# Rescheduling of the first feed-forward group after the attention tail: weight-chunk placement, load order, timing of the later tiles' normalise-and-turn, and engine order around it

A Trainium2 kernel in raw Bass, reviewed for correctness before it was run.

## The reference

~~~python
import numpy as np
import jax
import jax.numpy as jnp
def _softmax(x, axis=-1):
    return jax.nn.softmax(x, axis=axis)
def _gelu(x):
    return jax.nn.gelu(x, approximate=True)
def _silu(x):
    return jax.nn.silu(x)
def _sigmoid(x):
    return jax.nn.sigmoid(x)
def _layernorm(x, axis=-1, eps=1e-05):
    m = jnp.mean(x, axis=axis, keepdims=True)
    v = jnp.var(x, axis=axis, keepdims=True)
    return (x - m) / jnp.sqrt(v + eps)
def _scatter_add(tgt, idx, src, axis=0):
    return tgt.at[idx].add(src)
def _segment_sum(src, seg, n):
    return jax.ops.segment_sum(src, seg, n)
kernel_name = 'mk_sandwich_d1_jaxref_r8_333c8b'
def setup_inputs(seed: int=0):
    np.random.seed(seed)
    _w = jnp.asarray
    def _L0_attn_setup():
        import jax, jax.numpy as jnp
        import numpy as np
        B, N, HID = (1, 256, 512)
        H, KVH, D, W = (32, 8, 128, 64)
        THETA = 10000.0
        GATE_NORM = 16.0
        def rope(x, pos):
            half = jnp.arange(D // 2, dtype=jnp.float32)
            inv = 1.0 / THETA ** (2.0 * half / D)
            fr = pos[:, None].astype(jnp.float32) * inv[None, :]
            emb = jnp.concatenate([fr, fr], axis=-1)
            cos, sin = (jnp.cos(emb)[None, None], jnp.sin(emb)[None, None])
            x1, x2 = jnp.split(x, 2, axis=-1)
            rot = jnp.concatenate([-x2, x1], axis=-1)
            return x * cos + rot * sin
        def gla_scan(q, k, v, g):
            qt, kt, vt, gt = (jnp.moveaxis(t, 2, 0) for t in (q, k, v, g))
            b, h = (q.shape[0], q.shape[1])
            S0 = jnp.zeros((b, h, D, D), jnp.float32)
            def step(S, x):
                q_t, k_t, v_t, g_t = x
                S = S * jnp.exp(g_t)[..., None] + k_t[..., None] * v_t[..., None, :]
                return (S, jnp.einsum('bhk,bhkv->bhv', q_t, S))
            _, o = jax.lax.scan(step, S0, (qt, kt, vt, gt))
            return jnp.moveaxis(o, 0, 2)
        def sliding_window_attn(q, k, v):
            b, h, n, d = q.shape
            nb = n // W
            qb = q.reshape(b, h, nb, W, d)
            def two_blocks(x):
                xb = x.reshape(b, h, nb, W, d)
                prev = jnp.concatenate([jnp.zeros_like(xb[:, :, :1]), xb[:, :, :-1]], axis=2)
                return jnp.concatenate([prev, xb], axis=3)
            kb, vb = (two_blocks(k), two_blocks(v))
            scores = jnp.einsum('bhnqd,bhnkd->bhnqk', qb, kb) / jnp.sqrt(jnp.float32(d))
            a = jnp.arange(W)[:, None]
            c = jnp.arange(2 * W)[None, :]
            rel = a + W - c
            base = (rel >= 0) & (rel <= W)
            blk = jnp.arange(nb)[:, None, None]
            keypos = (blk - 1) * W + c[None]
            mask = base[None] & (keypos >= 0)
            scores = jnp.where(mask[None, None], scores, -jnp.inf)
            p = jax.nn.softmax(scores, axis=-1)
            ob = jnp.einsum('bhnqk,bhnkd->bhnqd', p, vb)
            return ob.reshape(b, h, n, d)
        key = jax.random.key(seed)
        ks = jax.random.split(key, 5)
        s = 0.02
        return {'hidden_states': jax.random.normal(ks[0], (B, N, HID), jnp.float32), 'Wq': jax.random.normal(ks[1], (HID, H * D), jnp.float32) * s, 'Wk': jax.random.normal(ks[2], (HID, KVH * D), jnp.float32) * s, 'Wv': jax.random.normal(ks[3], (HID, KVH * D), jnp.float32) * s, 'Wo': jax.random.normal(ks[4], (H * D, HID), jnp.float32) * s}
    _L0_attn_in = _L0_attn_setup()
    def _L0_ffn_setup():
        import jax, jax.numpy as jnp
        import numpy as np
        NF4_CODE = jnp.array([-1.0, -0.6961928009986877, -0.5250730514526367, -0.39491748809814453, -0.28444138169288635, -0.18477343022823334, -0.09105003625154495, 0.0, 0.07958029955625534, 0.16093020141124725, 0.24611230194568634, 0.33791524171829224, 0.44070982933044434, 0.5626170039176941, 0.7229568362236023, 1.0], dtype=jnp.float32)
        BLOCKSIZE = 64
        def nf4_quant_dequant(w):
            shape = w.shape
            flat = w.reshape(-1, BLOCKSIZE)
            absmax = jnp.max(jnp.abs(flat), axis=1, keepdims=True)
            normalized = flat / jnp.where(absmax == 0, 1.0, absmax)
            bounds = (NF4_CODE[:-1] + NF4_CODE[1:]) * 0.5
            idx = jnp.searchsorted(bounds, normalized)
            return (NF4_CODE[idx] * absmax).reshape(shape)
        key = jax.random.key(seed)
        k1, k2, k3, kx = jax.random.split(key, 4)
        D, H = (512, 1376)
        scale = 0.02
        w1 = jax.random.normal(k1, (H, D), jnp.float32) * scale
        w2 = jax.random.normal(k2, (H, D), jnp.float32) * scale
        w3 = jax.random.normal(k3, (D, H), jnp.float32) * scale
        x = jax.random.normal(kx, (2, 256, D), jnp.float32)
        return {'x': x, 'w1': w1, 'w2': w2, 'w3': w3}
    _L0_ffn_in = _L0_ffn_setup()
    _d = {'L0_attn_hidden_states': _L0_attn_in['hidden_states'], 'L0_attn_Wq': _L0_attn_in['Wq'], 'L0_attn_Wk': _L0_attn_in['Wk'], 'L0_attn_Wv': _L0_attn_in['Wv'], 'L0_attn_Wo': _L0_attn_in['Wo'], 'L0_ffn_w1': _L0_ffn_in['w1'], 'L0_ffn_w2': _L0_ffn_in['w2'], 'L0_ffn_w3': _L0_ffn_in['w3']}
    _x0 = _d['L0_attn_hidden_states']
    _d['L0_attn_hidden_states'] = jax.random.normal(jax.random.fold_in(jax.random.key(seed), 1), (2, 1024, 512), dtype=_x0.dtype)
    del _x0
    return _d
def reference(L0_attn_hidden_states, L0_attn_Wq, L0_attn_Wk, L0_attn_Wv, L0_attn_Wo, L0_ffn_w1, L0_ffn_w2, L0_ffn_w3):
    def _L0_attn_ref(hidden_states, Wq, Wk, Wv, Wo):
        import jax, jax.numpy as jnp
        import numpy as np
        B, N, HID = (1, 256, 512)
        H, KVH, D, W = (32, 8, 128, 64)
        THETA = 10000.0
        GATE_NORM = 16.0
        def rope(x, pos):
            half = jnp.arange(D // 2, dtype=jnp.float32)
            inv = 1.0 / THETA ** (2.0 * half / D)
            fr = pos[:, None].astype(jnp.float32) * inv[None, :]
            emb = jnp.concatenate([fr, fr], axis=-1)
            cos, sin = (jnp.cos(emb)[None, None], jnp.sin(emb)[None, None])
            x1, x2 = jnp.split(x, 2, axis=-1)
            rot = jnp.concatenate([-x2, x1], axis=-1)
            return x * cos + rot * sin
        def gla_scan(q, k, v, g):
            qt, kt, vt, gt = (jnp.moveaxis(t, 2, 0) for t in (q, k, v, g))
            b, h = (q.shape[0], q.shape[1])
            S0 = jnp.zeros((b, h, D, D), jnp.float32)
            def step(S, x):
                q_t, k_t, v_t, g_t = x
                S = S * jnp.exp(g_t)[..., None] + k_t[..., None] * v_t[..., None, :]
                return (S, jnp.einsum('bhk,bhkv->bhv', q_t, S))
            _, o = jax.lax.scan(step, S0, (qt, kt, vt, gt))
            return jnp.moveaxis(o, 0, 2)
        def sliding_window_attn(q, k, v):
            b, h, n, d = q.shape
            nb = n // W
            qb = q.reshape(b, h, nb, W, d)
            def two_blocks(x):
                xb = x.reshape(b, h, nb, W, d)
                prev = jnp.concatenate([jnp.zeros_like(xb[:, :, :1]), xb[:, :, :-1]], axis=2)
                return jnp.concatenate([prev, xb], axis=3)
            kb, vb = (two_blocks(k), two_blocks(v))
            scores = jnp.einsum('bhnqd,bhnkd->bhnqk', qb, kb) / jnp.sqrt(jnp.float32(d))
            a = jnp.arange(W)[:, None]
            c = jnp.arange(2 * W)[None, :]
            rel = a + W - c
            base = (rel >= 0) & (rel <= W)
            blk = jnp.arange(nb)[:, None, None]
            keypos = (blk - 1) * W + c[None]
            mask = base[None] & (keypos >= 0)
            scores = jnp.where(mask[None, None], scores, -jnp.inf)
            p = jax.nn.softmax(scores, axis=-1)
            ob = jnp.einsum('bhnqk,bhnkd->bhnqd', p, vb)
            return ob.reshape(b, h, n, d)
        b, n, _ = hidden_states.shape
        grp = H // KVH
        q = hidden_states @ Wq
        k = hidden_states @ Wk
        v = hidden_states @ Wv
        g = k
        q = q.reshape(b, n, H, D).transpose(0, 2, 1, 3)
        k = k.reshape(b, n, KVH, D).transpose(0, 2, 1, 3)
        v = v.reshape(b, n, KVH, D).transpose(0, 2, 1, 3)
        g = g.reshape(b, n, KVH, D).transpose(0, 2, 1, 3)
        k = jnp.repeat(k, grp, axis=1)
        v = jnp.repeat(v, grp, axis=1)
        g = jnp.repeat(g, grp, axis=1)
        sq, sk, sv = (q, k, v)
        qs = jax.nn.softmax(q.astype(jnp.float32), axis=-1)
        ks_ = jax.nn.softmax(k.astype(jnp.float32), axis=-1)
        gs = jax.nn.log_sigmoid(g.astype(jnp.float32)) / GATE_NORM
        o_lin = gla_scan(qs, ks_, v.astype(jnp.float32), gs)
        pos = jnp.arange(n)
        sq = rope(sq, pos)
        sk = rope(sk, pos)
        y = sliding_window_attn(sq, sk, sv)
        o_ = 0.5 * y + 0.5 * o_lin
        o_ = o_.astype(jnp.bfloat16).astype(jnp.float32)
        o = o_.transpose(0, 2, 1, 3).reshape(b, n, H * D) @ Wo
        return o
    def _L0_ffn_ref(x, w1, w2, w3):
        import jax, jax.numpy as jnp
        import numpy as np
        NF4_CODE = jnp.array([-1.0, -0.6961928009986877, -0.5250730514526367, -0.39491748809814453, -0.28444138169288635, -0.18477343022823334, -0.09105003625154495, 0.0, 0.07958029955625534, 0.16093020141124725, 0.24611230194568634, 0.33791524171829224, 0.44070982933044434, 0.5626170039176941, 0.7229568362236023, 1.0], dtype=jnp.float32)
        BLOCKSIZE = 64
        def nf4_quant_dequant(w):
            shape = w.shape
            flat = w.reshape(-1, BLOCKSIZE)
            absmax = jnp.max(jnp.abs(flat), axis=1, keepdims=True)
            normalized = flat / jnp.where(absmax == 0, 1.0, absmax)
            bounds = (NF4_CODE[:-1] + NF4_CODE[1:]) * 0.5
            idx = jnp.searchsorted(bounds, normalized)
            return (NF4_CODE[idx] * absmax).reshape(shape)
        dq1 = nf4_quant_dequant(w1)
        dq2 = nf4_quant_dequant(w2)
        dq3 = nf4_quant_dequant(w3)
        gate = jnp.einsum('bsd,hd->bsh', x, dq1)
        up = jnp.einsum('bsd,hd->bsh', x, dq2)
        h = jax.nn.silu(gate) * up
        return jnp.einsum('bsh,dh->bsd', h, dq3)
    x = L0_attn_hidden_states
    x = x + _layernorm(_L0_attn_ref(_layernorm(x, axis=-1), L0_attn_Wq, L0_attn_Wk, L0_attn_Wv, L0_attn_Wo), axis=-1)
    x = x + _layernorm(_L0_ffn_ref(_layernorm(x, axis=-1), L0_ffn_w1, L0_ffn_w2, L0_ffn_w3), axis=-1)
    return x
_drawn_inputs = setup_inputs
def setup_inputs(seed=0):
    import zlib
    import numpy as np
    out = dict(_drawn_inputs(seed))
    spreads = {}
    factors = {}
    for name, (base, spread) in spreads.items():
        noise = np.random.default_rng([zlib.crc32(name.encode()), seed]).standard_normal(out[name].shape)
        drawn = base * np.exp(spread * noise) if base else spread * noise
        out[name] = jnp.asarray(drawn.astype(out[name].dtype))
    for name, factor in factors.items():
        out[name] = (out[name] * factor).astype(out[name].dtype)
    return out
~~~

## The kernel before

This version passed the check below.

Parts that the change does not touch are left out, as marked.

~~~python
from contextlib import ExitStack
import numpy as np
import concourse.bass as bass
from concourse import mybir
F32 = mybir.dt.float32
F16 = mybir.dt.float16
BF16 = mybir.dt.bfloat16
ALU = mybir.AluOpType
ACT = mybir.ActivationFunctionType
AX = mybir.AxisListType
P = 128
HID = 512
NC = HID // P
HEADS, KVH = 32, 8
GRP = HEADS // KVH
BATCH, SEQ, WIN = 2, 1024, 64
TILES = BATCH * SEQ // P
TPB = SEQ // P
STEP = 4
TURNS = KVH * TILES
STEPS = TURNS // STEP
FFN = 1376
FC = (FFN + P - 1) // P
FLAST = FFN - (FC - 1) * P
QW = GRP * P
KVW = 2 * P
WW = QW + KVW + HID
WSCALE = 256.0
HSCALE = 16.0
ATT_SCALE = float(P) ** -0.5
EPS = 1e-5
MASKED = -1e30
ARENA_BASE = 16512
ARENA = 229368 - 16512 - 24
BLK = 64
# ... lines 36 to 40 left out
PEEL = 4
LATE = 28
NF4_STEPS = (range(0, 2), range(2, 6), range(6, 11), range(11, 15))
CODE = np.array([-1.0, -0.6961928009986877, -0.5250730514526367, -0.39491748809814453,
# ... lines 45 to 47 left out
BOUND = ((CODE[:-1] + CODE[1:]) * np.float32(0.5)).astype(np.float32)
DELTA = (CODE[1:] - CODE[:-1]).astype(np.float32)
# ... lines 50 to 84 left out
def layer(nc, x, wq, wk, wv, wo, wa, wb, cosc, sinc, winmask, causal, cumsum, identc, keepc, scales, dq, out):
# ... lines 86 to 91 left out
    with ExitStack() as whole:
        def sem(name):
            return whole.enter_context(nc.semaphore(name))
        whole.enter_context(nc.sbuf_tensor("arena", [P, ARENA // 4], F32))
# ... lines 96 to 99 left out
        def sb(name, shape, dt=F32):
# ... lines 101 to 103 left out
            assert top <= ARENA
            at[name] = off
            return place(name, shape, dt, off)
        at = {}
        bank = [whole.enter_context(nc.psum_tensor(f"bank{j}", [P, 512], F32)) for j in range(8)]
        xh = sb("xh", [P, NC, TILES, P], F16)
# ... lines 110 to 112 left out
        stats = {n: [sb(n + "_st", [P, TILES, 6]), sb(n + "_mv", [P, TILES, 2]), sb(n + "_sd", [P, TILES]),
                     sb(n + "_rs", [P, TILES]), sb(n + "_shift", [P, TILES])] for n in ("x", "att", "new")}
        yst = sb("yst", [P, STEP, 6])
        ymv = sb("ymv", [P, STEP, 2])
        ysd = sb("ysd", [P, STEP])
        yrs = sb("yrs", [P, STEP])
        ysh = sb("ysh", [P, STEP])
        wh = sb("wh", [P, 8, WW], F16)
        wl = sb("wl", [P, 8, WW], F16)
        xn = sb("xn", [P, STEP, HID])
        raw_qkv = sb("raw_qkv", [P, QW + KVW])
        raw_o = sb("raw_o", [P, HID])
        f_s = sb("f_s", [P, 8, NF4_PIECE])
        qs = sb("qs", [P, 2, 512])
        kc = sb("kc", [P, 2, P])
        ks = sb("ks", [P, 2, P])
        kabs = sb("kabs", [P, 2, P])
        ke = sb("ke", [P, 2, P])
        qc = sb("qc", [P, 2, 512])
        qe = sb("qe", [P, 2, 512])
        qrT = sb("qrT", [P, 2, 2, GRP, WIN])
        qtT = sb("qtT", [P, 2, 2, GRP, WIN])
        pr = sb("pr", [P, 2, 512])
# ... lines 136 to 167 left out
        ksum = sb("ksum", [P, 2, 1])
        rks = sb("rks", [P, 2, 1])
        qmx = sb("qmx", [P, 2, GRP])
        nqm = sb("nqm", [P, 2, GRP])
        qsum = sb("qsum", [P, 2, GRP])
        rq = sb("rq", [P, 2, GRP])
        pmx = sb("pmx", [P, 2, GRP])
        psm = sb("psm", [P, 2, GRP])
        rp = sb("rp", [P, 2, GRP])
        f_safe = sb("f_safe", [P, NF4_MAXIMA])
        PQ, PKV, X0, X1, SC, SM, PO, PW = bank
        kneg = PKV[:, 2 * P:3 * P]
        ked = SM[:, 0:P]
        su = SM[:, 0:P]
        stage = f_s[:].rearrange("p a n -> p (a n)")
        w_raw = [raw_qkv[:]] + [stage[:, 1536 + 768 * j:2304 + 768 * j] for j in range(NC - 1)]
        o_raw = [raw_o[:], pa[:, 0, :], pa[:, 1, :], qtT[:, 0].rearrange("p b h n -> p (b h n)")]
        xr = [place(f"xr{j}", [P, HID], F32, at["wh"] + 2048 * j if j < STEP else at["qc"] + 2048 * (j - STEP))
              for j in range(2 * STEP)]
        hh = place("hh", [P, 2, 512], F16, at["wh"] + 8192)
        hl = place("hl", [P, 2, 512], F16, at["wl"] + 8192)
        sg = place("sg", [P, 2, 512], F32, at["qs"])
        hf = place("hf", [P, 2, 512], F32, at["kc"])
        yo = place("yo", [P, STEP, HID], F32, at["cos"])
        w12_at = [at["raw_qkv"], at["wl"], at["wl"] + 4096, at["wh"] + 10240, at["wh"] + 14336, at["wl"] + 10240,
                  at["wl"] + 14336, at["qrT"], at["f_s"] + 8192, at["f_s"] + 12288, at["qc"]]
        w3_at = [at["pa"], at["pa"] + 2048, at["oT"], at["va"], at["vm"], at["qtT"], at["qtT"] + 2048, at["pr"],
                 at["pr"] + 2048, at["gh"], at["kt"]]
        w12 = [place(f"w12_{c}", [P, 2, 2, NC, P], F16, w12_at[c]) for c in range(FC)]
        w3 = [place(f"w3_{c}", [P, 2, HID], F16, w3_at[c]) for c in range(FC)]
        names = """q_done kv_done small_done qrT_done at_done sc_done pt_done u_done qsT_done ktT_done o_done
            wo_done v_ev ke_ev e1_ev l1_ev q_exp dec_ev krT_ev qrT_ev p_exp ktT_ev oT_ev
            kmx_d nkm_a kabs_ev kneg_d krope_d g_d gl_d rks_d kt_d qmx_d nqm_a qrope_d rq_d qt_d pmx_d
            rp_d pm_d pa_ev su_d em_d sr_d acc_d qrope_p krope_p qn_p pn_p
            wqk_sc wqk_hi wqk_lo wo_sc wo_hi wo_lo w0_hi raw_a raw_b consts z_id
            x_st x_mv x_var x_ln x_rs x_shift x_norm x_turned x_hi x_lo zeroed id_in
            f_blk_in f_in f_maxd f_safed f_recd f_rowd f_row_out f_rec_in f_abs_in f_nrmd f_sd f_ad f_dqd
            f_hid f_lod f_out""".split()
        s = {n: sem("s_" + n) for n in names}
        x_in = [sem(f"x_in{g}") for g in range(TILES // STEP)]
        w_raw_in = [sem(f"w_raw_in{j}") for j in range(NC)]
        o_raw_in = [sem(f"o_raw_in{j}") for j in range(NC)]
        r = {n: sem("res_" + n) for n in """att_st att_mv att_var att_ln att_sd att_rs att_shift new_st new_mv new_var new_ln new_sd new_rs new_shift
            z x1 xn turned high low""".split()}
        xr_in = [sem(f"res_in{j}") for j in range(2 * STEP)]
        f = {n: sem("ffn_" + n) for n in "gate up sg hf hh hl y yq st mv var sd rs shift z za o oa".split()}
        f_out = [sem(f"ffn_out{q}") for q in range(STEP)]
        part_columns = ((0, 256), (256, 512), (512, 768), (QW + KVW, WW))
        def part_of(job, part):
            lo, hi = part_columns[part]
            if part == 3:
                first = isinstance(job, int) and job < NC
                return (o_raw[job] if first else raw_o[:]), lo, hi, s["wo_sc"], s["wo_hi"], s["wo_lo"], job + 1
            return (raw_qkv[:, lo:hi], lo, hi, s["wqk_sc"], s["wqk_hi"], s["wqk_lo"], job * 3 + (part + 1))
        split_before = lambda part: 0 if part == 3 else 3 * NC
        x_bank = bank[0:4]
        acc = rows
        t_index = lambda t: t.i % (TILES // STEP)
        w12_in = [(x_in[c], 16) for c in range(3)] + [(m, 48) for m in w_raw_in] + [(m, 16) for m in o_raw_in]
        w3_in = [(x_in[3], 16), (s["consts"], 96), (s["id_in"], 16)] + w12_in[3:FC - 1] + [(s["raw_b"], (STEPS - NC) * 16)]
        together = lambda c: 3 <= c < FC - 1
        def x_tile_at(n):
            return n + 2 if n is not None and 2 <= n < TILES - 2 else None
        G, U, turn_bank, Y = bank[0], bank[1], bank[2:4], bank[4:8]
        LAST = TURNS - TILES
        width = lambda c: P if c < FC - 1 else FLAST
        TURN_FROM = STEP
        tiles_of = lambda c: range(STEP + 2 * (c - TURN_FROM), STEP + 2 * (c - TURN_FROM) + 2)
        early = [("x", t) for t in range(STEP)]
        EARLY_TURN = LAST + 9
        within = {c: [("x", t) for t in tiles_of(c - 1)] if c > TURN_FROM else [] for c in range(FC)}
        items = early + [item for c in range(FC) for item in within[c]]
        where = {item: n for n, item in enumerate(items)}
        def item_at(n):
            return early[n - EARLY_TURN] if n is not None and 0 <= n - EARLY_TURN < len(early) else None
        def shown(item):
            j = item[1]
            tb = PW if item in early else turn_bank[where[item] % 2]
            src = [xn[:, j % STEP, c * P:(c + 1) * P] for c in range(NC)]
            return src, tb[:].rearrange("p (c n) -> p c n", c=NC), xh[:, :, j, :], xl[:, :, j, :]
        def rows_of(g, q):
            return rows[:].rearrange("p (g q) n -> p g q n", q=STEP)[:, g, q, :]
        def after(eng, sm, per, g, n):
            v = g * per + n
            if isinstance(v, int) and v <= 0:
                return
            eng.wait_ge(sm, v)
        last_turn = Tile(STEPS - 1, STEP - 1)
        natural = lambda a: a.rearrange("p (n a) -> p a n", a=2)
        paired = lambda a: a.rearrange("p (a n) -> p a n", a=2)
        LATE_STEPS = {3: ((31, range(0, 4)),), 4: ((31, range(4, 9)),), 5: ((31, range(9, 14)),),
                      6: ((31, range(14, 15)), (32, range(0, 4))), 7: ((32, range(4, 9)),),
                      8: ((32, range(9, 14)),), 9: ((32, range(14, 15)),)}
        late_number = lambda j, k: 15 * (j - NF4_IN_TURNS) + k
        late_slot = lambda j, k: late_number(j, k) % 4
        block = whole.enter_context(nc.Block())
        @block.sync
        def _(sp):
# ... lines 266 to 272 left out
            def load_weights(c, k, job):
                sp.wait_ge(s["wqk_lo"], job * 3)
                sp.dma_start(raw_qkv[:, 0:QW], wq_v[c, k]).then_inc(s["raw_a"], 16)
                sp.dma_start(raw_qkv[:, QW:QW + P], wk_v[c, k]).then_inc(s["raw_a"], 16)
                sp.dma_start(raw_qkv[:, QW + P:], wv_v[c, k]).then_inc(s["raw_a"], 16)
                sp.wait_ge(s["wo_lo"], job)
                sp.dma_start(raw_o[:], wo_v[c, k]).then_inc(s["raw_b"], 16)
# ... lines 280 to 316 left out
            def nf4_transfers(j, mat, mat_next):
# ... lines 318 to 322 left out
                store_piece(j - 1)
            def load_residual(t):
                if t >= 2 * STEP:
                    sp.wait_ge(r["x1"], t - 2 * STEP + 1)
                sp.dma_start(xr[t % (2 * STEP)][:], x_rows[:, t, :]).then_inc(xr_in[t % (2 * STEP)], 16)
            def load_half(c, mat):
                sp.dma_start(w12[c][:, :, mat].rearrange("p l c n -> p l (c n)"), dq[piece_number(c, mat)])\
                    .then_inc(w12_in[c][0], 16)
            def load_w12(c):
                for mat in range(2):
                    load_half(c, mat)
# ... lines 334 to 357 left out
                    store_rows(1)
                    load_blocks(2)
                    load_piece(1)
                    load_reciprocals(1, 0)
                else:
                    nf4_transfers(c - NF4_FIRST, 0, 0)
            with sp.Fori(1, 5) as k:
                for c in range(NC):
                    load_weights(c, k + 1, k * NC + (NC + c))
                    nf4_transfers(k * NC + (c - NF4_FIRST), 0, 0)
            for i in range(5 * NC, LATE):
                load_weights(i % NC, i // NC + 1, i + NC)
                nf4_transfers(i - NF4_FIRST, chunk_of(i - NF4_FIRST)[1], chunk_of(i + 1 - NF4_FIRST)[1])
            for i in range(LATE, STEPS):
                nf4_transfers(i - NF4_FIRST, chunk_of(i - NF4_FIRST)[1], chunk_of(i + 1 - NF4_FIRST)[1])
                if i == LATE:
                    wait_tile(sp, s["wo_done"], Tile(LATE, 0).back(1))
                    sp.wait_ge(s["f_out"], 16 * 26)
                    for t in range(STEP):
                        load_residual(t)
                    for c in range(3):
                        load_w12(c)
            wait_tile(sp, s["o_done"], last_turn.back(1))
            load_w3(0)
            wait_tile(sp, s["o_done"], last_turn)
            load_w3(1)
            wait_tile(sp, s["wo_done"], last_turn)
            for t in range(STEP, 2 * STEP):
                load_residual(t)
            load_w12(3)
            load_w3(2)
            load_w3(3)
            load_w12(4)
            load_w3(4)
            load_maxima(31, 1)
            store_piece(30)
            sp.wait_ge(s["f_out"], 16 * 30)
            load_w12(5)
            load_w3(5)
            for t in range(2 * STEP, TILES):
                load_residual(t)
            store_rows(32)
            load_piece(32)
            load_reciprocals(32, 2)
            load_w12(6)
            load_w3(6)
            load_w12(7)
            load_w3(7)
            load_w3(8)
            sp.wait_ge(s["f_ad"], 14 * NF4_IN_TURNS)
            load_w12(8)
            load_w12(9)
            load_w3(9)
            sp.wait_ge(r["x1"], TILES - 2)
            sp.wait_ge(s["f_out"], 16 * 31)
            load_half(10, 0)
            load_maxima(32, 2)
            store_piece(31)
            sp.wait_ge(s["f_out"], 16 * 32)
# ... lines 417 to 431 left out
        def _(pool):
            nc.gpsimd.memset(vm[:], 0.0).then_inc(s["z_id"], 1)
            def rotate_q(t):
                r = t.p % 2
                wait_tile(pool, s["qrope_d"], t)
                nc.gpsimd.tensor_tensor(qc[:, r, :], qc[:, r, :], qs[:, r, :], ALU.add).then_inc(s["qrope_p"], 1)
            def rotate_k(t):
                r = t.p % 2
# ... lines 440 to 453 left out
            def split_low(job, part):
                src, lo, hi, _, high, low, n = part_of(job, part)
                pool.wait_ge(high, n - split_before(part))
                nc.gpsimd.tensor_tensor(wl[:, job % 8, lo:hi], src, wh[:, job % 8, lo:hi], ALU.subtract).then_inc(low, 1)
            def add_step(j, k, first, step):
                pool.wait_ge(s["f_sd"], j * 15 + (k + 1))
                if k == 1:
                    if not (isinstance(j, int) and j == 0):
                        pool.wait_ge(s["f_dqd"], j)
                    nc.gpsimd.tensor_tensor(f_acc[:], f_s[:, first, :], f_s[:, step, :], ALU.add).then_inc(s["f_ad"], 1)
                elif k > 1:
                    pool.wait_ge(s["f_ad"], j * 14 + (k - 1))
                    nc.gpsimd.tensor_tensor(f_acc[:], f_acc[:], f_s[:, step, :], ALU.add).then_inc(s["f_ad"], 1)
            def nf4_add(t):
                if isinstance(t.i, int) and t.i < NF4_FIRST:
# ... lines 469 to 497 left out
            turns(pool, turn)
            rotate_q(last_turn)
            softmax_q(last_turn)
            softmax_p(last_turn)
            nf4_add(last_turn)
            def low_hidden(g, c):
                n = width(c)
# ... lines 505 to 524 left out
        def _(act):
# ... lines 526 to 556 left out
            def decays(t):
                r = t.p % 2
                wait_tile(act, s["small_done"], t)
                nc.scalar.activation(krT[:, 1 - r, :], SM[:, 260:260 + WIN], ACT.Copy)
                wait_tile(act, s["sc_done"], t, 1)
                nc.scalar.activation(krT[:, 2 + r, :], SM[:, 260 + WIN:260 + P], ACT.Copy).then_inc(s["krT_ev"], 1)
                wait_tile(act, s["qt_d"], t, 2)
# ... lines 564 to 566 left out
            def copy_qrT(t):
                wait_tile(act, s["qrT_done"], t)
                wait_tile(act, s["sc_done"], t, 2)
                nc.scalar.activation(qrT[:, t.p % 2].rearrange("p b h n -> p h b n"),
                                     X0[:].rearrange("p (h b n) -> p h b n", h=GRP, b=2), ACT.Copy)\
# ... lines 572 to 590 left out
            def split_high(i, job, part):
# ... lines 592 to 603 left out
                act.wait_ge(scaled, n - split_before(part))
                nc.scalar.activation(wh[:, job % 8, lo:hi], src, ACT.Copy).then_inc(high, 1)
            def copy_o(t):
                wait_tile(act, s["o_done"], t)
# ... lines 608 to 621 left out
            def normalise(kind, t):
                act.wait_ge(r[kind + "_shift"], t + 1 if t < STEP else STEP + 1)
                if kind == "new":
                    if t < STEP:
                        act.wait_ge(s["x_turned"], TILES)
                    else:
                        act.wait_ge(r["turned"], where[("x", t - STEP)] + 1)
                nc.scalar.activation(xn[:, t % STEP, :] if kind == "new" else rows[:, t, :], rows[:, t, :],
                                     ACT.Identity, scale=stats[kind][3][:, t:t + 1],
                                     bias=stats[kind][4][:, t:t + 1]).then_inc(r["xn" if kind == "new" else "z"], 1)
            def inverse_deviation(kind, var, ln, rs, ts, n):
                act.wait_ge(var, n)
# ... lines 634 to 652 left out
            def turn(t):
# ... lines 654 to 664 left out
                if n is not None and 0 <= n - LAST - 7 < STEP:
                    tile_deviation("new", n - LAST - 7)
                k_exps(t)
                if n == 0:
# ... lines 669 to 686 left out
                if n is not None and 0 <= n - LAST - 8 < STEP:
                    normalise("new", n - LAST - 8)
                if l1.real():
                    copy_ktT(l1)
            def first_high(job):
                act.wait_ge(w_raw_in[job], 48)
                nc.scalar.activation(wh[:, job, 0:QW + KVW], w_raw[job], ACT.Copy, scale=WSCALE).then_inc(s["w0_hi"], 1)
            act.preload_act_table_set("natural_log_exp_and_others")
            first_high(0)
# ... lines 696 to 703 left out
            turns(act, turn)
            def silu(g, c):
                n = width(c)
                after(act, f["gate"], FC, g, c + 1)
# ... lines 708 to 714 left out
            def finish(g):
# ... lines 716 to 718 left out
                for q in range(1, STEP, 2):
                    after(act, f_out[q], 16, g, 0)
                    nc.scalar.activation(natural(yo[:, q, :]), paired(Y[q][:]), ACT.Identity, scale=yrs[:, q:q + 1],
                                         bias=ysh[:, q:q + 1]).then_inc(f["za"], 1)
            l1, l2, l3 = last_turn, last_turn.back(1), last_turn.back(2)
            copy_o(l3)
            q_exps(l1)
            decays(l1)
            copy_qrT(l1)
            copy_pa(l2)
            p_exps(l1)
            copy_ktT(l1)
            copy_o(l2)
            silu(0, 0)
            copy_pa(l1)
            high_hidden(0, 0)
            copy_o(l1)
            silu(0, 1)
            nf4_high(30)
            high_hidden(0, 1)
            later_deviation("att")
            for t in range(STEP, 2 * STEP):
                normalise("att", t)
            for c in range(2, FC):
                for item in within[c]:
                    high(item)
                silu(0, c)
                high_hidden(0, c)
                if c == 6:
                    nf4_high(31)
                if c == 9:
                    nf4_high(32)
                if c < TILES // STEP:
                    for t in range(c * STEP, (c + 1) * STEP):
                        normalise("att", t)
                if c >= TURN_FROM:
                    if c == TURN_FROM:
                        later_deviation("new")
                    for t in tiles_of(c):
                        if t < TILES:
                            normalise("new", t)
            finish(0)
            with act.Fori(1, TILES // STEP) as g:
                for c in range(FC):
                    silu(g, c)
                    high_hidden(g, c)
                finish(g)
        @block.vector
        def _(dve):
            nc.vector.memset(sr[:], 0.0).then_inc(s["sr_d"], 1)
            nc.vector.memset(krT[:], 0.0).then_inc(s["z_id"], 1)
            nc.vector.memset(f_col[:], 0.0).then_inc(s["z_id"], 1)
            cos_b = lambda t, n: cos[:, t.i % 2, t.p, :].unsqueeze(1).to_broadcast([P, n, P // 2])
            sin_b = lambda t, half, n: sin[:, t.i % 2, t.p, half, :].unsqueeze(1).to_broadcast([P, n, P // 2])
            def rope(t, src, n, dc, ds, done):
                s4 = src.rearrange("p (h a n) -> p h a n", h=n, a=2)
# ... lines 775 to 798 left out
            def use_q(t):
# ... lines 800 to 803 left out
                wait_tile(dve, s["qrT_done"], t, 2)
                rope(t, PQ[:], GRP, qc[:, r, :], qs[:, r, :], s["qrope_d"])
            def gla_k(t):
                r = t.p % 2
# ... lines 808 to 831 left out
            def p_max(t):
                r = t.p % 2
                wait_tile(dve, s["sc_done"], t)
                nc.vector.tensor_reduce(pmx[:, r, :], SC[:].rearrange("p (h n) -> p h n", h=GRP), AX.X, ALU.max,
                                        negate=True).then_inc(s["pmx_d"], 1)
# ... lines 837 to 841 left out
            def merge(t):
                wait_tile(dve, s["at_done"], t)
                wait_tile(dve, s["pn_p"], t)
                v = pr[:, t.p % 2, :]
                half = lambda a: a.rearrange("p (h n) -> p h n", h=GRP)[:, 0:2, 0:WIN]
                nc.vector.scalar_tensor_tensor(out=half(v), in0=half(X1[:]), scalar=0.0, in1=half(v),
                                               op0=ALU.max, op1=ALU.add)
# ... lines 849 to 897 left out
            def nf4(t):
# ... lines 899 to 903 left out
                for k in NF4_STEPS[t.p]:
                    if k >= 8:
                        dve.wait_ge(s["f_ad"], j * 14 + max(k - 8, 1))
                    elif not (isinstance(j, int) and j == 0):
                        dve.wait_ge(s["f_ad"], j * 14 - (6 - k if k < 7 else 0))
                    nc.vector.tensor_scalar(f_s[:, k % 8, :], f_nrm[:], float(BOUND[k]), float(DELTA[k]),
                                            ALU.is_gt, ALU.mult).then_inc(s["f_sd"], 1)
            def late_nf4(j, steps):
# ... lines 912 to 917 left out
            def nf4_end(j):
# ... lines 919 to 922 left out
                nc.vector.scalar_tensor_tensor(out=f_dq[:], in0=f_acc[:], scalar=float(CODE[0]), in1=f_absb[:],
                                               op0=ALU.add, op1=ALU.mult).then_inc(s["f_dqd"], 1)
            def nf4_low(j):
                dve.wait_ge(s["f_hid"], j + 1)
                nc.vector.scalar_tensor_tensor(out=f_w[:, 1, :], in0=f_dq[:], scalar=WSCALE, in1=f_w[:, 0, :],
                                               op0=ALU.mult, op1=ALU.subtract).then_inc(s["f_lod"], 1)
            def variance(kind, sst, smv, svar, tiles, eps):
                st, mv, sd = stats[kind][0:3]
                for t in tiles:
                    if kind == "new":
                        dve.wait_ge(r["x1"], t + 1)
                    nc.vector.bn_stats(st[:, t, :], rows[:, t, :]).then_inc(sst, 1)
# ... lines 935 to 948 left out
            def x_shift(g):
                shift("x", s["x_rs"], g + 1, slice(g * STEP, (g + 1) * STEP), s["x_shift"])
            def statistics(kind, tiles):
                variance(kind, r[kind + "_st"], r[kind + "_mv"], r[kind + "_var"], tiles,
                         EPS * WSCALE * WSCALE if kind == "att" else EPS)
# ... lines 954 to 968 left out
            def turn(t):
# ... lines 970 to 973 left out
                if t.p in (1, 2) and not (isinstance(t.i, int) and t.i <= NF4_FIRST):
                    (nf4_end if t.p == 1 else nf4_low)(t.i - (NF4_FIRST + 1))
                if l1.real():
                    gla_k(l1)
# ... lines 978 to 996 left out
                if n is not None and 0 <= n - LAST - 3 < STEP:
                    statistics("att", range(n - LAST - 3, n - LAST - 2))
                if n is not None and 0 <= n - LAST - 4 < STEP:
                    tile_shift("att", n - LAST - 4)
                if n is not None and 0 <= n - LAST - 6 < STEP:
                    statistics("new", range(n - LAST - 6, n - LAST - 5))
                if n is not None and 0 <= n - LAST - 7 < STEP:
                    tile_shift("new", n - LAST - 7)
                if l1.real():
                    p_sums(l1)
# ... lines 1007 to 1017 left out
            def first_low(job):
                dve.wait_ge(s["w0_hi"], job + 1)
                nc.vector.scalar_tensor_tensor(out=wl[:, job, 0:QW + KVW], in0=w_raw[job], scalar=WSCALE,
                                               in1=wh[:, job, 0:QW + KVW], op0=ALU.mult, op1=ALU.subtract)\
                    .then_inc(s["wqk_lo"], 3)
            x_statistics(0)
# ... lines 1024 to 1038 left out
            turns(dve, turn)
            def hidden(g, c):
                n = width(c)
                after(dve, f["sg"], FC, g, c + 1)
# ... lines 1043 to 1047 left out
            def finish(g):
# ... lines 1049 to 1064 left out
                after(dve, f["rs"], 1, g, 1)
                nc.vector.scalar_tensor_tensor(out=ysh[:, :], in0=ymv[:, :, 0], scalar=-1.0, in1=yrs[:, :],
                                               op0=ALU.mult, op1=ALU.mult).then_inc(f["shift"], 1)
                for n, q in enumerate(range(0, STEP, 2)):
                    after(dve, f_out[q], 16, g, 0)
                    nc.vector.tensor_scalar(natural(yo[:, q, :]), paired(Y[q][:]), ymv[:, q, 0:1], yrs[:, q:q + 1],
                                            ALU.subtract, ALU.mult).then_inc(f["z"], 1)
                for n, q in enumerate(range(0, STEP, 2)):
                    after(dve, f["z"], STEP // 2, g, n + 1)
                    nc.vector.tensor_tensor(yo[:, q, :], yo[:, q, :], rows_of(g, q), ALU.add).then_inc(f["o"], 1)
            later = lambda g: range(g * STEP, (g + 1) * STEP)
            l1, l2, l3 = last_turn, last_turn.back(1), last_turn.back(2)
            q_sums(l1)
            gla_k(l1)
            merge(l2)
            add_out(l3)
            state(l2)
            p_max(l1)
            p_sums(l1)
            gla_q(l1)
            merge(l1)
            add_out(l2)
            hidden(0, 0)
            nf4_end(30)
            add_out(l1)
            statistics("att", later(1))
            hidden(0, 1)
            nf4_low(30)
            statistics("att", later(2))
            statistics("att", later(3))
            later_shift("att")
            for c in range(2, FC):
                for item in within[c]:
                    low(item)
                if c == 10:
                    nf4_low(32)
                hidden(0, c)
                if c == 2:
                    nf4_blocks(32)
                    nf4_rows(32)
                    nf4_scaled(31)
                if c <= TILES // STEP:
                    statistics("new", later(c - 1))
                if c == TURN_FROM:
                    later_shift("new")
                for j, steps in LATE_STEPS.get(c, ()):
                    if j == 32 and steps[0] == 0:
                        dve.wait_ge(s["f_sd"], 15 * 32)
                        nf4_scaled(32)
                    late_nf4(j, steps)
                if c == 6:
                    nf4_end(31)
                if c == 7:
                    nf4_low(31)
                if c == 9:
                    nf4_end(32)
            finish(0)
            with dve.Fori(1, TILES // STEP) as g:
                for c in range(FC):
                    hidden(g, c)
                finish(g)
        @block.tensor
        def _(pe):
            slot = lambda t: (t.i // NC) % 2 * NC
            def turn_x(t, tb):
                pe.wait_ge(s["x_norm"], t + 1)
                for c in range(NC):
# ... lines 1132 to 1143 left out
            def turn_q(t):
# ... lines 1145 to 1147 left out
                for h in range(GRP):
                    last = nc.tensor.transpose(X0[:, h * P:(h + 1) * P], qc[:, r, h * P:(h + 1) * P], ident[:])
                last.then_inc(s["qrT_done"], 1)
            def gla_scores(t):
# ... lines 1152 to 1154 left out
                wait_tile(pe, s["pa_ev"], t, 1)
                half = lambda a: a.rearrange("p (h n) -> p h n", h=GRP)[:, 0:2, 0:WIN]
                nc.tensor.matmul(half(X1[:]), identb[:], half(cau[:]), start=True, stop=False)
                nc.tensor.matmul(X1[:, 2 * P:], identb[:], cau[:, 2 * P:], start=False, stop=False)
# ... lines 1159 to 1166 left out
            def project_out(t):
# ... lines 1168 to 1177 left out
                for h in range(GRP):
                    for k, w in enumerate((wh, wl)):
                        last = nc.tensor.matmul(PW[:], oT[:, t.p % 2, h].rearrange("p b n -> p (b n)"),
                                                w[:, sl + h, QW + KVW:WW],
                                                start=(h == 0 and k == 0), stop=(h == GRP - 1 and k == 1))
                last.then_inc(s["wo_done"], 1)
            def project(t, dst, lo, hi, done):
                sl = slot(t)
                n = 0
                for c in range(NC):
                    for a, w in ((xh, wh), (xh, wl), (xl, wh)):
                        av = a[:].rearrange("p c (g q) n -> p c g q n", q=STEP)[:, c, t_index(t), t.p, :]
                        last = nc.tensor.matmul(dst, av, w[:, sl + c, lo:hi], start=(n == 0), stop=(n == 3 * NC - 1))
# ... lines 1191 to 1201 left out
            def scores(t):
# ... lines 1203 to 1208 left out
                for b in range(2):
                    high = 2 + r if b else 3 - r
                    keys = krT[:, low:high + 1:high - low, :]
                    for hp in range(2):
                        j = 2 * b + hp
                        last = nc.tensor.matmul(SC[:, j * P:(j + 1) * P],
                                                qrT[:, r, b, 2 * hp:2 * hp + 2, :].rearrange("p h n -> p (h n)"), keys,
                                                start=False, stop=(j == 3))
                last.then_inc(s["sc_done"], 1)
            def probabilities(t):
                r = t.p % 2
# ... lines 1220 to 1292 left out
            turns(pe, turn)
            def half_hidden(g, c, kind, todo):
                n = width(c)
                dst, free, done = (G, "sg", "gate") if kind == "g" else (U, "hf", "up")
# ... lines 1297 to 1300 left out
                for d in range(NC):
# ... lines 1302 to 1306 left out
                    if k == 3 * NC:
                        last.then_inc(f[done], 1)
                    if todo:
                        turn_item(todo.pop(0))
            def down(g, c):
                n = width(c)
# ... lines 1313 to 1324 left out
                last.then_inc(f["y"], 1)
            l1, l2, l3 = last_turn, last_turn.back(1), last_turn.back(2)
            decays_and_krT(l1)
            project_out(l3)
# ... lines 1329 to 1332 left out
            pe.wait_ge(r["low"], len(early))
            wait_tile(pe, s["q_exp"], l1)
            half_hidden(0, 0, "g", [])
            scores(l1)
            qsT_and_ktT(l1)
            output(l2)
            wait_tile(pe, s["kabs_ev"], l1)
            wait_tile(pe, s["gl_d"], l1)
            half_hidden(0, 0, "u", [])
            project_out(l2)
            gla_scores(l1)
            inter_and_update(l1)
            probabilities(l1)
            half_hidden(0, 1, "g", [])
            output(l1)
            half_hidden(0, 1, "u", [])
            half_hidden(0, 2, "g", [])
            project_out(l1)
            half_hidden(0, 2, "u", [])
            wait_tile(pe, s["acc_d"], l1)
            down(0, 0)
            down(0, 1)
            for c in range(3, FC):
                todo = list(within[c])
                half_hidden(0, c, "g", todo)
                half_hidden(0, c, "u", todo)
                down(0, c - 1)
            down(0, FC - 1)
            with pe.Fori(1, TILES // STEP) as g:
                for c in range(FC):
                    half_hidden(g, c, "g", [])
                    half_hidden(g, c, "u", [])
                    if c:
                        down(g, c - 1)
                down(g, FC - 1)
def constants():
    half = np.arange(P // 2, dtype=np.float32)
    inv = (np.float32(1.0) / np.power(np.float32(10000.0), np.float32(2.0) * half / np.float32(P))).astype(np.float32)
    fr = np.arange(SEQ, dtype=np.float32)[:, None] * inv[None, :]
    lay = lambda a: np.ascontiguousarray(a.reshape(TPB, P, P // 2).transpose(1, 0, 2).reshape(P, 2, STEP, P // 2))
    fold = np.float32(np.sqrt(ATT_SCALE) / WSCALE)
    cos = lay(np.cos(fr).astype(np.float32) * fold)
    sn = lay(np.sin(fr).astype(np.float32) * fold)
    sin = np.ascontiguousarray(np.stack([-sn, sn], axis=3))
    a = np.arange(P)[:, None] % WIN
    slot = np.arange(P)[None, :]
    win = np.zeros((P, 2, 2, 2, P), np.float32)
    c0 = np.where(slot < WIN, slot + WIN, slot - WIN)
    c1 = slot
# ... lines 1382 to 1420 left out
def kernel(L0_attn_hidden_states, L0_attn_Wq, L0_attn_Wk, L0_attn_Wv, L0_attn_Wo, L0_ffn_w1, L0_ffn_w2, L0_ffn_w3):
# ... lines 1422 to 1430 left out
    args = [nc.dram_tensor(k, v.shape, mybir.dt.from_np(v.dtype), kind="ExternalInput").ap() for k, v in arrays.items()]
    scales = nc.dram_tensor("scales", (NF4_PIECES, 2 * NF4_MAXIMA, P), F32, kind="Internal").ap()
    dq = nc.dram_tensor("dequantised", (NF4_PIECES, P, 2, NF4_PIECE), F16, kind="Internal").ap()
    out = nc.dram_tensor("out", (BATCH, SEQ, HID), F32, kind="ExternalOutput").ap()
# ... lines 1435 to 1437 left out
~~~

## The change

The change tries to shorten the hand-over from the last attention turns to the first feed-forward group. Chunk 3 of w1/w2 moves into the space of `qrT`, free once the last scores are done, so it can be fetched before the last output projection; the second batch of residual loads goes behind the weights. The second layernorm's normalise-and-turn work for tiles 4 to 15 starts two chunks later, at `TURN_FROM = 6`, with three tiles per chunk turned during the "u" half. ACT runs `silu` before the splits of turned tiles, and DVE runs `hidden(0, 1)` before the last `add_out`.

~~~diff
--- before.py
+++ after.py
@@ -188,10 +188,10 @@
         hl = place("hl", [P, 2, 512], F16, at["wl"] + 8192)
         sg = place("sg", [P, 2, 512], F32, at["qs"])
         hf = place("hf", [P, 2, 512], F32, at["kc"])
         yo = place("yo", [P, STEP, HID], F32, at["cos"])
-        w12_at = [at["raw_qkv"], at["wl"], at["wl"] + 4096, at["wh"] + 10240, at["wh"] + 14336, at["wl"] + 10240,
-                  at["wl"] + 14336, at["qrT"], at["f_s"] + 8192, at["f_s"] + 12288, at["qc"]]
+        w12_at = [at["raw_qkv"], at["wl"], at["wl"] + 4096, at["qrT"], at["wh"] + 10240, at["wh"] + 14336, at["wl"] + 10240,
+                  at["wl"] + 14336, at["f_s"] + 8192, at["f_s"] + 12288, at["qc"]]
         w3_at = [at["pa"], at["pa"] + 2048, at["oT"], at["va"], at["vm"], at["qtT"], at["qtT"] + 2048, at["pr"],
                  at["pr"] + 2048, at["gh"], at["kt"]]
         w12 = [place(f"w12_{c}", [P, 2, 2, NC, P], F16, w12_at[c]) for c in range(FC)]
         w3 = [place(f"w3_{c}", [P, 2, HID], F16, w3_at[c]) for c in range(FC)]
@@ -230,10 +230,10 @@
             return n + 2 if n is not None and 2 <= n < TILES - 2 else None
         G, U, turn_bank, Y = bank[0], bank[1], bank[2:4], bank[4:8]
         LAST = TURNS - TILES
         width = lambda c: P if c < FC - 1 else FLAST
-        TURN_FROM = STEP
-        tiles_of = lambda c: range(STEP + 2 * (c - TURN_FROM), STEP + 2 * (c - TURN_FROM) + 2)
+        TURN_FROM = 6
+        tiles_of = lambda c: range(STEP + 3 * (c - TURN_FROM), STEP + 3 * (c - TURN_FROM) + 3)
         early = [("x", t) for t in range(STEP)]
         EARLY_TURN = LAST + 9
         within = {c: [("x", t) for t in tiles_of(c - 1)] if c > TURN_FROM else [] for c in range(FC)}
         items = early + [item for c in range(FC) for item in within[c]]
@@ -378,18 +378,19 @@
                     for c in range(3):
                         load_w12(c)
             wait_tile(sp, s["o_done"], last_turn.back(1))
             load_w3(0)
+            wait_tile(sp, s["sc_done"], last_turn)
+            load_w12(3)
             wait_tile(sp, s["o_done"], last_turn)
             load_w3(1)
             wait_tile(sp, s["wo_done"], last_turn)
-            for t in range(STEP, 2 * STEP):
-                load_residual(t)
-            load_w12(3)
             load_w3(2)
             load_w3(3)
             load_w12(4)
             load_w3(4)
+            for t in range(STEP, 2 * STEP):
+                load_residual(t)
             load_maxima(31, 1)
             store_piece(30)
             sp.wait_ge(s["f_out"], 16 * 30)
             load_w12(5)
@@ -739,11 +740,11 @@
             later_deviation("att")
             for t in range(STEP, 2 * STEP):
                 normalise("att", t)
             for c in range(2, FC):
+                silu(0, c)
                 for item in within[c]:
                     high(item)
-                silu(0, c)
                 high_hidden(0, c)
                 if c == 6:
                     nf4_high(31)
                 if c == 9:
@@ -1085,12 +1086,12 @@
             merge(l1)
             add_out(l2)
             hidden(0, 0)
             nf4_end(30)
+            hidden(0, 1)
             add_out(l1)
+            nf4_low(30)
             statistics("att", later(1))
-            hidden(0, 1)
-            nf4_low(30)
             statistics("att", later(2))
             statistics("att", later(3))
             later_shift("att")
             for c in range(2, FC):
@@ -1102,10 +1103,10 @@
                 if c == 2:
                     nf4_blocks(32)
                     nf4_rows(32)
                     nf4_scaled(31)
-                if c <= TILES // STEP:
-                    statistics("new", later(c - 1))
+                if 3 <= c <= 5:
+                    statistics("new", later(c - 2))
                 if c == TURN_FROM:
                     later_shift("new")
                 for j, steps in LATE_STEPS.get(c, ()):
                     if j == 32 and steps[0] == 0:
@@ -1353,9 +1354,9 @@
             down(0, 0)
             down(0, 1)
             for c in range(3, FC):
                 todo = list(within[c])
-                half_hidden(0, c, "g", todo)
+                half_hidden(0, c, "g", [])
                 half_hidden(0, c, "u", todo)
                 down(0, c - 1)
             down(0, FC - 1)
             with pe.Fori(1, TILES // STEP) as g:
~~~

## The check

The check is the build for the chip, then a run in the instruction-level simulator with its race detector on. The run must end, and the outputs must be finite and agree with the reference within bounds. The ways it can end:

A. it passes
B. a data race: two accesses to the same memory (SBUF, PSUM or DRAM) that nothing orders, a PSUM bank conflict among them
C. a semaphore race: a wait that different increments can meet, or an increment or clear that is not ordered with a wait and can change what the wait sees
D. deadlock or hang: instructions wait on each other for ever, whether the build finds the cycle, the simulator stops, or the run times out
E. NaN or inf turns up in an output or on the way
F. wrong values: finite, but they differ from the reference by more than the check allows
G. a read of memory that was never written or still holds another tile's data, or an access out of bounds
H. the build refuses the kernel: no space, an operand or instruction that the hardware rules do not allow, or a check of the builder such as low-precision accumulation
I. the chip stops the program with an error

## The review, before the run

**Least trusted place: chunk 6 on ACT and DVE.** `TURN_FROM` moves from 4 to 6, and 6 is also the chunk at which both engines handle NF4 piece 31.

ACT at c = 6, in program order:
1. `silu(0, 6)`, no items, `high_hidden(0, 6)`.
2. `if c == 6: nf4_high(31)`. This makes the high half from `f_dq`, so it needs `f_dqd` at 32. Only `nf4_end` increments `f_dqd`, once per piece, so it needs DVE's `nf4_end(31)`.
3. `if c == TURN_FROM: later_deviation("new")`, which produces the deviation of tiles 4 to 15.
4. `normalise("new", 4..6)`, which waits for `new_shift` at `STEP + 1`.

DVE at c = 6, in program order:
1. `hidden(0, 6)`.
2. `if c == TURN_FROM: later_shift("new")`. The visible use `shift("x", s["x_rs"], g + 1, ...)` shows that a shift waits for its reciprocal deviation. That needs the deviation, which ACT supplies through `later_deviation`, so this needs ACT's step 3.
3. `late_nf4(31, 14..14)` and the first steps of piece 32.
4. `if c == 6: nf4_end(31)`, which raises `f_dqd` to 32.

ACT stands at step 2 until DVE reaches its step 4. DVE stands at step 2 until ACT reaches its step 3. Both queues run in order, so neither wait can be met. With `TURN_FROM = 4` the deviation and shift exchange finished two chunks before the piece 31 exchange, so the orders never crossed. The rest then stalls: PE waits in chunk 7's "u" half for tile 4's `xn`, and SP cannot store piece 31.

The hidden bodies are `nf4_high`, `later_deviation` and `later_shift`. `nf4_high(31)` must wait for `nf4_end(31)`, or nothing in the old version would have ordered its read of `f_dq` after that write. `later_shift` multiplies by the deviation's reciprocal, so it must follow ACT.

**Other places checked**
- `w12[3]` on `qrT`: 2·2·4·128 F16 is 4096 bytes, exactly the size of `qrT`. The last reader is `scores(last_turn)`, and SP waits for `sc_done` of that turn. `xr[4..7]` cover only `qc` and `qe`. Safe.
- `w12[4..7]` in the upper halves of `wh` and `wl`: the last job's slots are 4 to 7, and these loads follow `wo_done` of the last turn. Safe.
- Chunk 3's semaphore: the same two w12 transfers and one w3 transfer share `w_raw_in[0]`, 48 in all. Counts are unchanged.
- Readiness of chunk 3's data in DRAM: the old load also had only the explicit `f_out >= 16 * 26` wait ahead of it, and the new one still follows it.
- SP's new `sc_done` wait: PE issues `scores(l1)` before `output(l2)` and needs nothing later from SP for it. No cycle.
- Residuals 4 to 7 after chunk 4: they still precede the waits on `x1`. No cycle.
- Tile coverage: `tiles_of` gives 4–6, 7–9, 10–12, 13–15 for c = 6 to 9. `within` turns them at c = 7 to 10, twelve items. `where[("x", t)] = t`.
- Three items over two turn banks: item 6 reuses item 4's bank while "u" is open. ACT's `silu` needs only the finished "g" half, then `high` runs. DVE runs `low` before `hidden`. This order closes without a cycle.
- `xn` slots: tile t waits for tile t−4 to be turned. For c = 7 those are tiles 3 to 5, which are turned in time.
- `statistics("new", later(c - 2))` at c = 3, 4, 5 covers tiles 4 to 15 before c = 6.
- `hidden(0, 1)` before `add_out(l1)`: PE finishes "u" of chunk 1 after `output(l1)`, so the attention operands under `hf` are dead. `project_out(l1)` needs nothing that this delays.
- Numerics: the arithmetic is unchanged.

None of the earlier changed accesses shows an unordered pair, so the stall should be the first failure.

A 3%, B 3%, C 1%, D 91%, E 0%, F 1%, G 1%, H 0%, I 0%.

Forecast: D.

## The result

The version deadlocked.

~~~text
DeadlockException: Deadlock detected!
simulate(): machine quiescent with 36 timeline(s) still parked — deadlock:
  core 0 I-11736: parked on DeviceAcquire { device: Engine { engine: PE, component: WAIT_STAGE }, role: OTHER, parts: DeviceParts { mask: 65535, mode: 0 } }
  core 0 I-11736: parked on SemWait { wait: SyncWait { sync_type: semaphore, id: 216, ant_name: Some("res_xn"), wait_mode: sem_ge_imm, wait_value: Some(5), wait_reg: None }, receive_overhead_ns: 29 }
  core 0 I-11737: parked on DeviceAcquire { device: Engine { engine: PE, component: WAIT_STAGE }, role: OTHER, parts: DeviceParts { mask: 65535, mode: 0 } }
  core 0 I-11738: parked on DeviceAcquire { device: Engine { engine: PE, component: WAIT_STAGE }, role: OTHER, parts: DeviceParts { mask: 65535, mode: 0 } }
  core 0 I-11739: parked on DeviceAcquire { device: Engine { engine: PE, component: WAIT_STAGE }, role: OTHER, parts: DeviceParts { mask: 65535, mode: 0 } }
  core 0 I-11740: parked on DeviceAcquire { device: Engine { engine: PE, component: WAIT_STAGE }, role: OTHER, parts: DeviceParts { mask: 65535, mode: 0 } }
  core 0 I-11741: parked on DeviceAcquire { device: Engine { engine: PE, component: WAIT_STAGE }, role: OTHER, parts: DeviceParts { mask: 65535, mode: 0 } }
  core 0 I-11742: parked on DeviceAcquire { device: Engine { engine: PE, component: WAIT_STAGE }, role: OTHER, parts: DeviceParts { mask: 65535, mode: 0 } }
  core 0 I-11744: parked on DeviceAcquire { device: Engine { engine: PE, component: WAIT_STAGE }, role: OTHER, parts: DeviceParts { mask: 65535, mode: 0 } }
  core 0 I-1189: parked on SemWait { wait: SyncWait { sync_type: semaphore, id: 184, ant_name: Some("s_f_dqd"), wait_mode: sem_ge_imm, wait_value: Some(32), wait_reg: None }, receive_overhead_ns: 0 }
  core 0 I-2178: parked on SemWait { wait: SyncWait { sync_type: semaphore, id: 182, ant_name: Some("s_f_sd"), wait_mode: sem_ge_imm
~~~

## The repair

A later version passed the same check. Against the failing version:

~~~diff
--- before.py
+++ after.py
@@ -736,23 +736,23 @@
             copy_o(l1)
             silu(0, 1)
             nf4_high(30)
             high_hidden(0, 1)
             later_deviation("att")
             for t in range(STEP, 2 * STEP):
                 normalise("att", t)
             for c in range(2, FC):
                 silu(0, c)
+                if c == 7:
+                    nf4_high(31)
                 for item in within[c]:
                     high(item)
                 high_hidden(0, c)
-                if c == 6:
-                    nf4_high(31)
                 if c == 9:
                     nf4_high(32)
                 if c < TILES // STEP:
                     for t in range(c * STEP, (c + 1) * STEP):
                         normalise("att", t)
                 if c >= TURN_FROM:
                     if c == TURN_FROM:
                         later_deviation("new")
                     for t in tiles_of(c):
~~~

## Which parts matter

Each of these was run through the same check:

- only the part of the repair at lines 745 to 745 (from `for item in within[c]:`) of the failing version: deadlocked, as before
- only the part of the repair at lines 748 to 749 (from `if c == 6:`) of the failing version: deadlocked, as before

## Why

**The cycle, in code order**

The change moved `TURN_FROM` from `STEP`, which is 4, to 6. This put the deviation exchange for tiles 4 to 15 in the same chunk as the end of NF4 piece 31.

At c = 6 ACT's program order is:
1. `silu(0, 6)` and `high_hidden(0, 6)`; `within[6]` is empty.
2. `if c == 6: nf4_high(31)`.
3. `if c == TURN_FROM: later_deviation("new")`.
4. `normalise("new", t)` for tiles 4, 5 and 6.

DVE's program order is:
1. `hidden(0, 6)`.
2. `if c == TURN_FROM: later_shift("new")`.
3. The last step of piece 31, `(31, range(14, 15))`, then `(32, range(0, 4))`.
4. `if c == 6: nf4_end(31)`, which ends in `.then_inc(s["f_dqd"], 1)`.

ACT waits at its step 2 for the 32nd increment of `f_dqd` (pieces 0 to 31). DVE supplies it at its step 4, behind `later_shift("new")`. That shift needs the deviation which ACT produces at its step 3. Each engine's next action stands behind its own wait.

With `TURN_FROM` at 4 the deviation exchange was over two chunks before piece 31 ended, so the two orders never crossed.

**The tool's message**

A wait on `s_f_dqd` with value 32 is parked, so piece 31 never ended. The message does not name the engine. The wait could be the one in `nf4_high(31)`; but if ids follow the order of the code, I-1189 lies before I-2178, and it may belong to SP, whose `load_maxima` body is left out. PE is parked on `res_xn` at 5. `tiles_of(6)` is 4, 5, 6 and these are turned at c = 7, so the first tile turned there is tile 4. Its `normalise` would be the fifth increment, and ACT never reaches it.

A wait on `s_f_sd` is also parked. Pool's `add_step` for the last step of piece 31 would need 31·15 + 15 = 480, and DVE has not issued that step. The text breaks off before the value, so this reading is an inference. Pool also waits for `f_dqd` at 32 for piece 32, but only after `f_sd` reaches 482. DVE cannot have reached that from behind `later_shift`.

**The repair**

It deletes `nf4_high(31)` at c = 6 and calls it at c = 7, after `silu(0, 7)` and before the `high(item)` loop. ACT then runs `later_deviation("new")` first, DVE passes `later_shift("new")`, finishes piece 31 in its chunk 6, and meets ACT's later wait. This cures the cycle: no wait is dropped, one is only placed after the work that DVE needs from ACT.

Both halves are needed, as the runs of parts show:
- The insertion alone deadlocked. The call at c = 6 is still there, so the same cycle stands.
- The deletion alone deadlocked. By reading, piece 31 then has no high half, and DVE's `nf4_low(31)` at c = 7 waits `f_hid` at `j + 1`, which is 32. `nf4_high(32)` comes only at c = 9 and depends in turn on DVE's `nf4_end(32)`.

The repair leaves everything else in the change as it was, and that version passed. So `w12[3]` on `qrT`, SP's new order, the move of `silu`, the DVE reordering and PE's `todo` move are not causes.

**Not settled**

The bodies of `nf4_high`, `later_deviation` and `later_shift` are left out. Whether the deletion-only run stopped at `nf4_low(31)` is not shown. Moving the call to the end of chunk 6, after the `normalise` loop, should also break the cycle (not run).

## On a chip

It would hang on a chip too: VectorE and ScalarE take their queues in strict order, and neither wait can be met. The Trainium skill's "Debugging Trainium Hangs" names an unsatisfiable set of semaphore waits as a cause of kernel hangs, which end in an execute timeout. That a chip run does so here is not run.

## The review in hindsight

The review was right, and named the call that the repair moves. The deciding step was to write out the order of ACT and of DVE at c = 6 side by side: "ACT stands at step 2 until DVE reaches its step 4. DVE stands at step 2 until ACT reaches its step 3." It got there by noticing that the new `TURN_FROM` equals the literal 6 in `if c == 6`, on both engines.

Its prediction of the consequence also matched the tool: PE stopped for tile 4's `xn`, shown as `res_xn` at 5, and a wait for `f_dqd` at 32 is parked, though the message does not name its engine.

It said openly which bodies it could not see and why each had to contain the wait it assumed. The repaired version keeps every other place it cleared, and passed, so those clearances agree with the runs. No real flaw shows.

## What to carry to other kernels

When a constant that schedules one exchange between two engines is moved, list every other exchange between the same two engines in the loop trips it now shares, and write both program orders side by side. If engine A waits for X before giving Y, and engine B waits for Y before giving X, in-order queues stop for good, even though every count is right. Moving one call can take two edits, the removal and the new place; here either alone still deadlocked.
